# Self-attention QKV and gate projections moved to three-product float32r splits, with in-place weight splitting during the first batch

A Trainium2 kernel in raw Bass, reviewed for correctness before it was run.

## The reference

~~~python
import numpy as np
import jax
import jax.numpy as jnp
def _softmax(x, axis=-1):
    return jax.nn.softmax(x, axis=axis)
def _gelu(x):
    return jax.nn.gelu(x, approximate=True)
def _silu(x):
    return jax.nn.silu(x)
def _sigmoid(x):
    return jax.nn.sigmoid(x)
def _layernorm(x, axis=-1, eps=1e-05):
    m = jnp.mean(x, axis=axis, keepdims=True)
    v = jnp.var(x, axis=axis, keepdims=True)
    return (x - m) / jnp.sqrt(v + eps)
def _scatter_add(tgt, idx, src, axis=0):
    return tgt.at[idx].add(src)
def _segment_sum(src, seg, n):
    return jax.ops.segment_sum(src, seg, n)
kernel_name = 'mk_decoder_preln_d1_seqx_r4_be807f'
def setup_inputs(seed: int=0):
    np.random.seed(seed)
    _w = jnp.asarray
    def _rec_inputs():
        import jax
        import jax.numpy as jnp
        _rk = jax.random.key(seed)
        x = -0.0002928 + 1 * jax.random.normal(jax.random.fold_in(_rk, 1), (16, 256, 256), jnp.float32)
        _lenS = 256 - jax.random.randint(jax.random.fold_in(_rk, 7), (16,), 0, max(1, 256 // 4) + 1, jnp.int32)
        _lenS2 = 120 - jax.random.randint(jax.random.fold_in(_rk, 8), (16,), 0, max(1, 120 // 4) + 1, jnp.int32)
        _ctx_1024P = jax.random.normal(jax.random.fold_in(_rk, 11), (16, 16, 256), jnp.float32)
        _ctx_1024c = jax.random.dirichlet(jax.random.fold_in(_rk, 511), 0.3 * jnp.ones((16,), jnp.float32), (16, 120))
        _ctx_1024t = jnp.einsum('bsk,bkd->bsd', _ctx_1024c, _ctx_1024P)
        _ctx_1024t = _ctx_1024t * jax.lax.rsqrt(jnp.mean(jnp.square(_ctx_1024t)) + 1e-12) * 0.953939
        ctx_1024 = -1.39393e-06 + 0.999914 * (_ctx_1024t + 0.3 * jax.random.normal(jax.random.fold_in(_rk, 611), (16, 120, 256), jnp.float32))
        return (x, ctx_1024)
    x, ctx_1024 = _rec_inputs()
    def _L0_attn_setup():
        import jax, jax.numpy as jnp
        import numpy as np
        D_MODEL = 256
        LN_EPS = 1e-05
        DEN_EPS = 1e-06
        def _layer_norm(x, g, b):
            mu = jnp.mean(x, axis=-1, keepdims=True)
            var = jnp.mean(jnp.square(x - mu), axis=-1, keepdims=True)
            return (x - mu) * jax.lax.rsqrt(var + LN_EPS) * g + b
        key = jax.random.key(seed)
        ks = jax.random.split(key, 7)
        s = 1.0 / np.sqrt(D_MODEL)
        x = jax.random.normal(ks[0], (4, 512, D_MODEL), dtype=jnp.float32)
        qkv_w = jax.random.uniform(ks[1], (D_MODEL, 3 * D_MODEL), jnp.float32, -s, s)
        qkv_b = jax.random.uniform(ks[2], (3 * D_MODEL,), jnp.float32, -s, s)
        gate_w = jax.random.uniform(ks[3], (D_MODEL, D_MODEL), jnp.float32, -s, s)
        gate_b = jax.random.uniform(ks[4], (D_MODEL,), jnp.float32, -s, s)
        ln_g = jnp.ones((D_MODEL,), jnp.float32)
        ln_b = jnp.zeros((D_MODEL,), jnp.float32)
        return {'x': x, 'qkv_w': qkv_w, 'qkv_b': qkv_b, 'gate_w': gate_w, 'gate_b': gate_b, 'ln_g': ln_g, 'ln_b': ln_b}
    _L0_attn_all = _L0_attn_setup()
    _L0_attn_in = {k: v for k, v in _L0_attn_all.items() if k in ('qkv_w', 'qkv_b', 'gate_w', 'gate_b', 'ln_g', 'ln_b')}
    del _L0_attn_all
    def _L0_xattn_setup():
        import jax, jax.numpy as jnp
        import numpy as np
        D_MODEL = 256
        N_HEADS = 16
        D_KEYS = D_MODEL // N_HEADS
        key = jax.random.key(seed)
        ks = jax.random.split(key, 11)
        B, L, S = (2, 512, 512)
        inp = {'queries': jax.random.normal(ks[0], (B, L, D_MODEL), dtype=jnp.float32), 'keys': jax.random.normal(ks[1], (B, S, D_MODEL), dtype=jnp.float32), 'values': jax.random.normal(ks[2], (B, S, D_MODEL), dtype=jnp.float32), 'Wq': jax.random.normal(ks[3], (D_MODEL, D_MODEL), dtype=jnp.float32) / np.sqrt(D_MODEL), 'bq': jax.random.normal(ks[4], (D_MODEL,), dtype=jnp.float32) / np.sqrt(D_MODEL), 'Wk': jax.random.normal(ks[5], (D_MODEL, D_MODEL), dtype=jnp.float32) / np.sqrt(D_MODEL), 'bk': jax.random.normal(ks[6], (D_MODEL,), dtype=jnp.float32) / np.sqrt(D_MODEL), 'Wv': jax.random.normal(ks[7], (D_MODEL, D_MODEL), dtype=jnp.float32) / np.sqrt(D_MODEL), 'bv': jax.random.normal(ks[8], (D_MODEL,), dtype=jnp.float32) / np.sqrt(D_MODEL), 'Wo': jax.random.normal(ks[9], (D_MODEL, D_MODEL), dtype=jnp.float32) / np.sqrt(D_MODEL), 'bo': jax.random.normal(ks[10], (D_MODEL,), dtype=jnp.float32) / np.sqrt(D_MODEL)}
        return inp
    _L0_xattn_all = _L0_xattn_setup()
    _L0_xattn_in = {k: v for k, v in _L0_xattn_all.items() if k in ('Wq', 'bq', 'Wk', 'bk', 'Wv', 'bv', 'Wo', 'bo')}
    del _L0_xattn_all
    def _L0_ffn_setup():
        import jax, jax.numpy as jnp
        import numpy as np
        DIM = 256
        HIDDEN = 256
        NUM_EXPERTS = 8
        TOP_K = 2
        key = jax.random.key(seed)
        ks = jax.random.split(key, 8)
        std = 0.02
        x = jax.random.normal(ks[0], (2, 256, DIM), dtype=jnp.float32)
        gate_w = jax.random.normal(ks[1], (NUM_EXPERTS, DIM), dtype=jnp.float32) * std
        w1 = jax.random.normal(ks[2], (NUM_EXPERTS, DIM, HIDDEN), dtype=jnp.float32) * std
        w2 = jax.random.normal(ks[3], (NUM_EXPERTS, HIDDEN, DIM), dtype=jnp.float32) * std
        w3 = jax.random.normal(ks[4], (NUM_EXPERTS, DIM, HIDDEN), dtype=jnp.float32) * std
        w1s = jax.random.normal(ks[5], (1, DIM, HIDDEN), dtype=jnp.float32) * std
        w2s = jax.random.normal(ks[6], (1, HIDDEN, DIM), dtype=jnp.float32) * std
        w3s = jax.random.normal(ks[7], (1, DIM, HIDDEN), dtype=jnp.float32) * std
        return {'x': x, 'gate_w': gate_w, 'w1': w1, 'w2': w2, 'w3': w3, 'w1s': w1s, 'w2s': w2s, 'w3s': w3s}
    _L0_ffn_all = _L0_ffn_setup()
    _L0_ffn_in = {k: v for k, v in _L0_ffn_all.items() if k in ('gate_w', 'w1', 'w2', 'w3', 'w1s', 'w2s', 'w3s')}
    del _L0_ffn_all
    return {'x': x, 'ctx_1024': ctx_1024, 'L0_attn_qkv_w': _L0_attn_in['qkv_w'], 'L0_attn_qkv_b': _L0_attn_in['qkv_b'], 'L0_attn_gate_w': _L0_attn_in['gate_w'], 'L0_attn_gate_b': _L0_attn_in['gate_b'], 'L0_attn_ln_g': _L0_attn_in['ln_g'], 'L0_attn_ln_b': _L0_attn_in['ln_b'], 'L0_xattn_Wq': _L0_xattn_in['Wq'], 'L0_xattn_bq': _L0_xattn_in['bq'], 'L0_xattn_Wk': _L0_xattn_in['Wk'], 'L0_xattn_bk': _L0_xattn_in['bk'], 'L0_xattn_Wv': _L0_xattn_in['Wv'], 'L0_xattn_bv': _L0_xattn_in['bv'], 'L0_xattn_Wo': _L0_xattn_in['Wo'], 'L0_xattn_bo': _L0_xattn_in['bo'], 'L0_ffn_gate_w': _L0_ffn_in['gate_w'], 'L0_ffn_w1': _L0_ffn_in['w1'], 'L0_ffn_w2': _L0_ffn_in['w2'], 'L0_ffn_w3': _L0_ffn_in['w3'], 'L0_ffn_w1s': _L0_ffn_in['w1s'], 'L0_ffn_w2s': _L0_ffn_in['w2s'], 'L0_ffn_w3s': _L0_ffn_in['w3s']}
def reference(x, ctx_1024, L0_attn_qkv_w, L0_attn_qkv_b, L0_attn_gate_w, L0_attn_gate_b, L0_attn_ln_g, L0_attn_ln_b, L0_xattn_Wq, L0_xattn_bq, L0_xattn_Wk, L0_xattn_bk, L0_xattn_Wv, L0_xattn_bv, L0_xattn_Wo, L0_xattn_bo, L0_ffn_gate_w, L0_ffn_w1, L0_ffn_w2, L0_ffn_w3, L0_ffn_w1s, L0_ffn_w2s, L0_ffn_w3s):
    import jax
    import jax.numpy as jnp
    def _L0_attn_ref(x, qkv_w, qkv_b, gate_w, gate_b, ln_g, ln_b):
        import jax, jax.numpy as jnp
        import numpy as np
        D_MODEL = 256
        LN_EPS = 1e-05
        DEN_EPS = 1e-06
        def _layer_norm(x, g, b):
            mu = jnp.mean(x, axis=-1, keepdims=True)
            var = jnp.mean(jnp.square(x - mu), axis=-1, keepdims=True)
            return (x - mu) * jax.lax.rsqrt(var + LN_EPS) * g + b
        B, T, D = x.shape
        xn = _layer_norm(x, ln_g, ln_b)
        qkv = xn @ qkv_w + qkv_b
        q, k, v = jnp.split(qkv, 3, axis=-1)
        gate = jax.nn.sigmoid(xn @ gate_w + gate_b)
        k = k * gate
        q = jax.nn.elu(q) + 1.0
        k = jax.nn.elu(k) + 1.0
        attn = jnp.einsum('btd,bsd->bts', q, k)
        mask = jnp.tril(jnp.ones((T, T), dtype=attn.dtype))
        attn = attn * mask
        out_num = jnp.einsum('bts,bsd->btd', attn, v)
        k_cumsum = jnp.cumsum(k, axis=1)
        out_den = jnp.sum(q * k_cumsum, axis=-1, keepdims=True) + DEN_EPS
        return out_num / out_den
    def _L0_xattn_ref(queries, keys, values, Wq, bq, Wk, bk, Wv, bv, Wo, bo):
        import jax, jax.numpy as jnp
        import numpy as np
        D_MODEL = 256
        N_HEADS = 16
        D_KEYS = D_MODEL // N_HEADS
        B, L, _ = queries.shape
        S = keys.shape[1]
        H, E = (N_HEADS, D_KEYS)
        scale = E ** (-0.5)
        q = (queries @ Wq.T + bq).reshape(B, L, H, E)
        k = (keys @ Wk.T + bk).reshape(B, S, H, E)
        v = (values @ Wv.T + bv).reshape(B, S, H, E)
        scores = jnp.einsum('blhe,bshe->bhls', q, k)
        attn = jax.nn.softmax(scores * scale, axis=-1)
        out = jnp.einsum('bhls,bshe->blhe', attn, v).reshape(B, L, H * E)
        return out @ Wo.T + bo
    def _L0_ffn_ref(x, gate_w, w1, w2, w3, w1s, w2s, w3s):
        import jax, jax.numpy as jnp
        import numpy as np
        DIM = 256
        HIDDEN = 256
        NUM_EXPERTS = 8
        TOP_K = 2
        bs, slen, dim = x.shape
        xt = x.reshape(bs * slen, dim)
        logits = xt @ gate_w.T
        scores = jax.nn.softmax(logits.astype(jnp.float32), axis=1).astype(x.dtype)
        top_scores, sel = jax.lax.top_k(scores, TOP_K)
        sel_flat = sel.reshape(-1)
        order = jnp.argsort(sel_flat, stable=True)
        top_scores_sorted = top_scores.reshape(-1)[order]
        token_idx = order // TOP_K
        eid = sel_flat[order]
        routed_in = xt[token_idx] * top_scores_sorted[:, None]
        out_routed = jnp.zeros_like(routed_in)
        for e in range(NUM_EXPERTS):
            m = (eid == e)[:, None]
            xe = jnp.where(m, routed_in, 0.0)
            h = jax.nn.silu(xe @ w1[e]) * (xe @ w3[e])
            out_routed = out_routed + jnp.where(m, h @ w2[e], 0.0)
        hs = jax.nn.silu(xt @ w1s[0]) * (xt @ w3s[0])
        out = hs @ w2s[0]
        out = out.at[token_idx].add(out_routed)
        return out.reshape(bs, slen, dim)
    x = x + _L0_attn_ref(_layernorm(x, axis=-1), L0_attn_qkv_w, L0_attn_qkv_b, L0_attn_gate_w, L0_attn_gate_b, L0_attn_ln_g, L0_attn_ln_b)
    x = x + _L0_xattn_ref(_layernorm(x, axis=-1), ctx_1024, ctx_1024, L0_xattn_Wq, L0_xattn_bq, L0_xattn_Wk, L0_xattn_bk, L0_xattn_Wv, L0_xattn_bv, L0_xattn_Wo, L0_xattn_bo)
    x = x + _L0_ffn_ref(_layernorm(x, axis=-1), L0_ffn_gate_w, L0_ffn_w1, L0_ffn_w2, L0_ffn_w3, L0_ffn_w1s, L0_ffn_w2s, L0_ffn_w3s)
    return x
_drawn_inputs = setup_inputs
def setup_inputs(seed=0):
    import zlib
    import numpy as np
    out = dict(_drawn_inputs(seed))
    spreads = {'L0_attn_ln_g': (1.0, 0.6), 'L0_attn_ln_b': (0.0, 0.1)}
    factors = {'L0_attn_gate_w': 8.0,
     'L0_attn_gate_b': 8.0,
     'L0_xattn_bq': 4.574,
     'L0_xattn_bk': 8.0,
     'L0_ffn_gate_w': 8.0,
     'L0_ffn_w1': 8.0,
     'L0_ffn_w2': 8.0,
     'L0_ffn_w3': 8.0,
     'L0_ffn_w1s': 3.918,
     'L0_ffn_w2s': 3.872,
     'L0_ffn_w3s': 3.864}
    for name, (base, spread) in spreads.items():
        noise = np.random.default_rng([zlib.crc32(name.encode()), seed]).standard_normal(out[name].shape)
        drawn = base * np.exp(spread * noise) if base else spread * noise
        out[name] = jnp.asarray(drawn.astype(out[name].dtype))
    for name, factor in factors.items():
        out[name] = (out[name] * factor).astype(out[name].dtype)
    return out
~~~

## The kernel before

This version passed the check below.

Parts that the change does not touch are left out, as marked.

~~~python
from contextlib import ExitStack
import concourse.bass as bass
import numpy as np
from concourse import mybir
P = 128
ALU = mybir.AluOpType
ACT = mybir.ActivationFunctionType
AX = mybir.AxisListType
F32 = mybir.dt.float32
F32R = mybir.dt.float32r
BF16 = mybir.dt.bfloat16
I32 = mybir.dt.int32
U32 = mybir.dt.uint32
LN_EPS = 1e-5
DEN_EPS = 1e-6
TOP_K = 2
def decoder_layer_kernel(
    nc: bass.Bass,
    x: bass.AP,
    ctx_mem: bass.AP,
    w_qkv: bass.AP,
    b_qkv: bass.AP,
# ... lines 23 to 40 left out
):
    B, T, D = x.shape
    S = ctx_mem.shape[1]
    E = w13.shape[0]
    HEADS = 16
    HD = D // HEADS
    KC = D // P
    TT = T // P
    NT = B * TT
    HC = P // HD
    QH = HC // 2
    UNITS = TT * KC * 2
    SCALE = float(HD) ** -0.5
    REGION = B * T + P
    IDLE_ROW = E * REGION
    ROW = D + 1
    RESULTS = B * T * TOP_K
    EXPERT_TILES = TOP_K * NT + E
    PR = 4
    rows_in = nc.dram_tensor("rows_in", (IDLE_ROW + P, ROW), F32, kind="Internal").ap()
    rows_out = nc.dram_tensor("rows_out", (RESULTS, D), F32, kind="Internal").ap()
    with ExitStack() as ctx:
        def sb(name, shape, dt=F32):
            return ctx.enter_context(nc.sbuf_tensor(name, shape, dt))
        def sem(name):
            return ctx.enter_context(nc.semaphore(name))
        banks = [ctx.enter_context(nc.psum_tensor(f"bank{i}", [P, 512], F32)) for i in range(8)]
        A, BB, C, DD, EE, FF, GG, HH = banks
        def half(bank):
            return bank[:].rearrange("p (a n) -> p a n", a=2)
        router_sb = sb("router_sb", [P, KC, E])
# ... lines 72 to 133 left out
        base = sb("base", [P, E])
        posx = sb("posx", [P, TT, E])
        posm = sb("posm", [P, TT, TOP_K, E])
        pos_f = sb("pos_f", [P, TT, TOP_K])
        pos_cur = sb("pos_cur", [P, TT, TOP_K], I32)
        xs = sb("xs", [P, TT, TOP_K, ROW])
        dest = sb("dest", [P, TT, TOP_K])
        x3n_t = sb("x3n_t", [P, KC, T])
        sth = sb("sth", [P, KC, T])
        sh = sb("sh", [P, KC, T])
        ebase = sb("ebase", [P, E])
        pad_i = sb("pad_i", [1, E], I32)
        attention = ExitStack()
        def old(name, shape):
            return attention.enter_context(nc.sbuf_tensor(name, shape, F32))
        w13_sb = old("w13_sb", [P, E, KC, 2 * D])
        w2_sb = old("w2_sb", [P, E, KC, D])
        low_room = old("low_room", [P, 7 * KC * D + (PR * QH + KC * HC) * S + KC * D + HEADS * 2 * HD])
        room_used = 0
        def piece(*shape):
            nonlocal room_used
            n = int(np.prod(shape))
            names = "abcd"[:len(shape)]
            view = low_room[:, room_used:room_used + n].rearrange(
                f"p ({' '.join(names)}) -> p {' '.join(names)}", **dict(zip(names, shape)))
            room_used += n
            return view
        wqkv_sb = piece(KC, 3 * D)
        wg_sb, wq_sb, wk_sb, wv_sb = (piece(KC, D) for _ in range(4))
        free_1 = room_used
        pr = piece(PR, QH, S)
        k_blk = piece(KC, HC, S)
        free_2 = room_used
        wo_sb = piece(KC, D)
        v_pad = piece(HEADS // 2, 2, 2 * HD)[0:S]
        p_full = old("p_full", [P, HEADS, T])
        p_t = p_full[0:S]
        xn_t = old("xn_t", [P, KC, T])
        kg1 = old("kg1", [P, KC, T])
        z1 = old("z1", [P, TT, D])
        z2 = old("z2", [P, TT, D])
        q_t, k_t = q1, kg1
        attention.close()
        raw = ExitStack()
        for name, t in (("w13_hi", w13_sb), ("w2_hi", w2_sb)):
            raw.enter_context(nc.sbuf_tensor(name + "_place", list(t.shape), F32))
        w13_raw = raw.enter_context(nc.sbuf_tensor("w13_raw", [P, E, KC, 2 * D], F32))
        raw.enter_context(nc.sbuf_tensor("room_rest", [P, low_room.shape[1] - E * KC * 2 * D], F32))
        w2_raw = raw.enter_context(nc.sbuf_tensor("w2_raw", [P, E, KC, D], F32))
        raw.close()
        w13_hi = sb("w13_hi", [P, E, KC, 2 * D], F32R)
        w2_hi = sb("w2_hi", [P, E, KC, D], F32R)
        w13_lo = sb("w13_lo", [P, E, KC, 2 * D], F32R)
        sb("room_rest_lo", [P, low_room.shape[1] - E * KC * 2 * D])
        w2_lo = sb("w2_lo", [P, E, KC, D], F32R)
        xe_hi, eh_hi, xe_lo, eh_lo = (sb(n, [P, 2, KC, P], F32R) for n in ("xe_hi", "eh_hi", "xe_lo", "eh_lo"))
# ... lines 190 to 200 left out
        ROUND = 4
        ROUNDS = (EXPERT_TILES - 5) // ROUND
# ... lines 203 to 215 left out
        GOT = 4
# ... lines 217 to 229 left out
        ctxt_s, k2_s, kblk_s, vpad_s, stats2_s, mv2_s, var2_s, rstd2_s, z2_s, z2t_s, q2t_s = (
            sem(n) for n in ("ctxt_s", "k2_s", "kblk_s", "vpad_s", "stats2_s", "mv2_s", "var2_s", "rstd2_s", "z2_s",
                             "z2t_s", "q2t_s"))
        max_s, sub_s, exp_s, pt_s, rec_s, ot_s, xb_s, x3_s = (
            sem(n) for n in ("max_s", "sub_s", "exp_s", "pt_s", "rec_s", "ot_s", "xb_s", "x3_s"))
        stats3_s, mv3_s, var3_s, rstd3_s, z3_s, z3t_p, x3t_s, lgt_p, lgt_s, lg_p, lg_s = (
            sem(n) for n in ("stats3_s", "mv3_s", "var3_s", "rstd3_s", "z3_s", "z3t_p", "x3t_s", "lgt_p", "lgt_s",
                             "lg_p", "lg_s"))
        top_s, topi_s, topf_s, diff_s, ediff_s, esum_s, erec_s, score_s, pick_s, pickb_s, rank_p = (
            sem(n) for n in ("top_s", "topi_s", "topf_s", "diff_s", "ediff_s", "esum_s", "erec_s", "score_s", "pick_s",
                             "pickb_s", "rank_p"))
        posx_s, base_s, posm_s, posf_s, pos_s, xs_s, scattered = (
            sem(n) for n in ("posx_s", "base_s", "posm_s", "posf_s", "pos_s", "xs_s", "scattered"))
        base0_s, vones_s, padi_s, padded, idle_in, tab_step, tab_s = (
            sem(n) for n in ("base0_s", "vones_s", "padi_s", "padded", "idle_in", "tab_step", "tab_s"))
        shared_in, w2_in = sem("shared_in"), sem("w2_in")
        xe_in = [sem("xe_in0"), sem("xe_in1")]
        ey_out = [sem("ey_out0"), sem("ey_out1")]
        xet_p, xet_s, h_p, eth_s, eu_s, eh_s, eht_p, eht_s, ey_p, ey_s, dest_s = (
            sem(n) for n in ("xet_p", "xet_s", "h_p", "eth_s", "eu_s", "eh_s", "eht_p", "eht_s", "ey_p", "ey_s",
                             "dest_s"))
        a_p, b_p, sth_s, su_s, sh_s, sy_p, x4_s = (
            sem(n) for n in ("a_p", "b_p", "sth_s", "su_s", "sh_s", "sy_p", "x4_s"))
        xdest_s, dstep_s, sum1_s, fin_s, fin_out, dest0_s = (
            sem(n) for n in ("xdest_s", "dstep_s", "sum1_s", "fin_s", "fin_out", "dest0_s"))
        raw_in = [sem(f"raw_in{k}") for k in range(4)]
        cols_p, cols_s, rows_b_in, w_self_in = (sem(n) for n in ("cols_p", "cols_s", "rows_b_in", "w_self_in"))
        hi_s, lo_s, lo_pool_s, xlo_s, hlo_s = (sem(n) for n in ("hi_s", "lo_s", "lo_pool_s", "xlo_s", "hlo_s"))
        got_in = [sem(f"got_in{k}") for k in range(GOT)]
        x_v = x.rearrange("b (j p) d -> b p j d", p=P)
        out_v = out.rearrange("b (j p) d -> b p j d", p=P)
        got_v = rows_out.rearrange("(b j p k) d -> b p j k d", j=TT, p=P, k=TOP_K)
        self_weights = ((wg_sb, w_gate), (wqkv_sb, w_qkv))
        weights = ((wk_sb, wk_t), (wv_sb, wv_t), (wq_sb, wq_t), (wo_sb, wo_t),
                   (router_sb, router_t))
        shared_weights = ((w13s_sb, w13s), (w2s_sb, w2s))
        vectors = (ln_g, ln_b, b_qkv[0:2 * D], b_gate, bq, bk, bk)
        rows = ((bv_row, b_qkv[2 * D:3 * D]), (bv2_row, bv), (bo_row, bo))
        N_COLS = 16 * len(vectors)
        N_CONST = 14
        block = ctx.enter_context(nc.Block())
        def after(eng, s, count):
            if not isinstance(count, int) or count > 0:
                eng.wait_ge(s, count)
        def apart(eng):
            eng.nop(nofuse=True)
        @block.sync
        def _(sp):
# ... lines 278 to 290 left out
            load_batch(1)
            sp.dma_start(w13_sb[:], w13.rearrange("e (c p) n -> p e c n", p=P)).then_inc(exp_w_in, 16)
            sp.dma_start(w2_sb[:], w2.rearrange("e (c p) n -> p e c n", p=P)).then_inc(exp_w_in, 16)
            with sp.Fori(2, B) as b:
                load_batch(b)
# ... lines 296 to 328 left out
        def _(act):
            k = 0
            for v in vectors:
                n = v.shape[0] // D
                act.dma_start(vec_rows[k:k + n, :], v.rearrange("(a d) -> a d", a=n)).then_inc(cols_in, 16)
                k += n
            for dst, v in rows:
                act.dma_start(dst[:], v.rearrange("(a d) -> a d", a=1).to_broadcast([P, D])).then_inc(rows_b_in, 16)
            act.wait_ge(cols_s, 1)
            HI = ([(w13_hi[:, e], w13_sb[:, e]) for e in range(E)] +
                  [(w2_hi[:, e:e + 2], w2_sb[:, e:e + 2]) for e in range(0, E, 2)])
            def high_parts(k):
                if k == 0:
                    act.wait_ge(exp_w_in, 32)
                for hi, w in HI[4 * k:4 * k + 4]:
                    act.copy(hi, w).then_inc(hi_s, 1)
            def norm_t(b):
                act.wait_ge(z1t_p, b + 1)
                after(act, v_p, b)
                for c in range(KC):
                    i = act.activation(xn_t[:, c, :], half(A)[:, c, :], ACT.Identity,
                                       bias=cols[:, B_, c:c + 1], scale=cols[:, G_, c:c + 1])
                i.then_inc(xnt_s, 1)
            def gate_tanh(b):
                act.wait_ge(gate_p, b + 1)
                for c in range(KC):
                    i = act.activation(th[:, c, :], half(A)[:, c, :], ACT.Tanh, bias=cols2[:, 1, c:c + 1], scale=0.5)
                i.then_inc(th_s, 1)
                act.wait_ge(th_s, b + 1)
                after(act, kg_s, b)
                act.activation(gate[:], th[:], ACT.Identity, bias=cols2[:, 3, 0:1], scale=0.5).then_inc(gate_s, 1)
            def q_exp(b):
                act.wait_ge(q_p, b + 1)
                after(act, qt_s, b)
                after(act, sc_p, b)
                for c in range(KC):
                    act.activation(eq[:, c, :], half(A)[:, c, :], ACT.Exp, bias=cols[:, BQ, c:c + 1])
                for c in range(KC):
                    i = act.activation(q1[:, c, :], half(A)[:, c, :], ACT.Identity, bias=cols2[:, 0, c:c + 1])
                i.then_inc(q1_s, 1)
            def k_exp(b):
# ... lines 370 to 372 left out
            def ctx_copy(b):
                act.wait_ge(ctxt_p, b + 1)
                after(act, v2_p, b)
                act.copy(ctx_t[:].rearrange("p c s -> p (c s)"), A[:, 0:KC * S]).then_inc(ctxt_s, 1)
            def k2_bias(b):
                act.wait_ge(k2_p, b + 1)
# ... lines 379 to 382 left out
            def z2_copy(b):
                act.wait_ge(z2t_p, b + 1)
                after(act, q2_p, b)
                act.copy(z2_t[:], half(BB)).then_inc(z2t_s, 1)
            def q2_scale(b):
                act.wait_ge(q2_p, b + 1)
# ... lines 389 to 396 left out
            def p_copy(b, u):
# ... lines 398 to 402 left out
                act.copy(p_t[:, h0:h0 + QH, j * P:(j + 1) * P],
                         bank[0:S, :].rearrange("s (h t) -> s h t", h=QH)).then_inc(pt_s, 1)
            def x3_copy(b):
                act.wait_ge(z3t_p, b + 1)
                after(act, b_p, b)
                act.copy(x3n_t[:], half(C)).then_inc(x3t_s, 1)
            def scale_rows(b):
                act.wait_ge(score_s, b + 1)
# ... lines 411 to 415 left out
            def shared_tanh(b):
                act.wait_ge(a_p, b + 1)
                after(act, sh_s, b)
                act.activation(sth[:], half(EE), ACT.Tanh, scale=0.5).then_inc(sth_s, 1)
            def router_exp(b):
                act.wait_ge(diff_s, b + 1)
                after(act, score_s, b)
                act.activation(ediff[:], diff[:], ACT.Exp).then_inc(ediff_s, 1)
            def turn(i, has1, has2, has3, more1, has4=True):
                j, l = i - 1, i - 2
                if has1:
                    ctx_copy(i)
                if isinstance(i, int) and 1 <= i < 4:
                    high_parts(i - 1)
                for u in range(UNITS + 1):
                    if has1 and u == 3:
                        q_exp(i)
                    if has1 and u == UNITS - 1:
                        z2_copy(i)
                    if has2 and u < UNITS:
                        soft_exp(j, u)
                    if has1 and u == 0:
                        gate_tanh(i)
                    if has1 and u == 1:
                        k2_bias(i)
                    if has3 and u == 5:
                        x3_copy(l)
                    if has2 and 2 <= u < UNITS:
                        p_copy(j, u - 2)
                    if has1 and u == 1:
                        k_exp(i)
                    if more1 and u == 6:
                        norm_t(i + 1)
                if has3:
                    router_exp(l)
                if has2:
                    p_copy(j, UNITS - 2)
                if has3:
                    shared_tanh(l)
                if has1:
                    q2_scale(i)
                if has2:
                    p_copy(j, UNITS - 1)
                if has3:
                    scale_rows(l)
            norm_t(0)
            act.wait_ge(cols_ready, 4)
            for i in range(4):
                turn(i, True, i >= 1, i >= 2, True, i >= 3)
            with act.Fori(4, B - 1) as i:
                turn(i, True, True, True, True)
            turn(B - 1, True, True, True, False)
            turn(B, False, True, True, False)
            turn(B + 1, False, False, True, False)
            turn(B + 2, False, False, False, False)
            def tile_copy_x(n, s):
                act.wait_ge(xet_p, n + 1)
                after(act, h_p, n - 1)
                act.copy(dest_all[:, bass.ds(n, 1)], xe[:, s, D:D + 1])
                after(act, xlo_s, n - 1)
                act.copy(xe_hi[:, s], (A, BB)[s][:, 0:D].rearrange("p (c t) -> p c t", c=KC)).then_inc(xet_s, 1)
            def tile_tanh(n, s):
                act.wait_ge(h_p, n + 1)
                after(act, eu_s, n - 1)
                act.activation(eth[:, s, :], (C, DD)[s][:, 0:D], ACT.Tanh, scale=0.5).then_inc(eth_s, 1)
            def tile_copy_h(n, s):
                act.wait_ge(eht_p, n + 1)
                after(act, ey_p, n - 1)
                after(act, hlo_s, n - 1)
                act.copy(eh_hi[:, s], (EE, FF)[s][:, 0:D].rearrange("p (c t) -> p c t", c=KC)).then_inc(eht_s, 1)
            def tile_step(n, s, ahead3=True, ahead2=True):
                if ahead3:
# ... lines 488 to 511 left out
        def _(pool):
# ... lines 513 to 546 left out
            g.affine_select(out=head_mask[:], in_=head_mask[:], compare_op=ALU.is_ge, fill=0.0, base=HD - 1,
                            pattern=[[HD, HC]], channel_multiplier=-1).then_inc(const, 1)
            pool.wait_ge(const, 1)
            g.dma_start(rows_in[IDLE_ROW:IDLE_ROW + P, :], pad_rows[:]).then_inc(idle_in, 16)
            def rstd(b, mv, mv_s, var, var_s, out_, out_s, twice, readers):
                pool.wait_ge(mv_s, b + 1)
                apart(pool)
                scale, offset = (1.0 + LN_EPS, LN_EPS * LN_EPS) if twice else (1.0, LN_EPS)
                g.tensor_scalar(var[:], mv[:, :, 1], scale, offset, ALU.mult, ALU.add).then_inc(var_s, 1)
                pool.wait_ge(var_s, b + 1)
                after(pool, readers, b)
                g.tensor_tensor(out_[:], var[:], minus_half[:], ALU.pow).then_inc(out_s, 1)
            def k_blocks(b, c):
                pool.wait_ge(k2_s, b + 1)
                after(pool, s_p, UNITS * b - UNITS // KC * (KC - 1 - c))
                g.tensor_tensor(k_blk[:, c], k2[:, c:c + 1, :].to_broadcast([P, HC, S]),
                                head_mask[:].rearrange("p (h a) -> p h a", a=1).to_broadcast([P, HC, S]),
                                ALU.mult).then_inc(kblk_s, 1)
            def residual_bias(b):
                pool.wait_ge(x2_s, b + 1)
                pool.wait_ge(z2_s, b + 1)
                x2 = x_all[:, bass.ds(b * TT, TT), :]
                g.tensor_tensor(x2, x2,
                                bo_row[:].rearrange("p (a d) -> p a d", a=1).to_broadcast([P, TT, D]),
                                ALU.add).then_inc(xb_s, 1)
# ... lines 572 to 589 left out
            def turn(i, has1, has2, has3, more1, has4=True):
                j, l = i - 1, i - 2
                if isinstance(i, int) and i == B + 1:
                    pool.wait_ge(hi_s, 4 * len(low_pieces))
                    pool.wait_ge(raw_in[1], 16)
                    es = low_pieces[1]
                    g.tensor_tensor(w13_lo[:, es], w13_raw[:, es], w13_hi[:, es], ALU.subtract).then_inc(lo_pool_s, 1)
                if more1:
                    rstd(i + 1, mv1, mv1_s, var1, var1_s, rstd1, rstd1_s, True, z1_s)
                if has2:
                    residual_bias(j)
                if has3:
                    rstd(l, mv3, mv3_s, var3, var3_s, rstd3, rstd3_s, False, z3_s)
                if has1:
                    k_blocks(i, 0)
                    rstd(i, mv2, mv2_s, var2, var2_s, rstd2, rstd2_s, False, z2_s)
                    k_blocks(i, 1)
                if has3:
                    mark_rows(l)
                    scatter(l)
            rstd(0, mv1, mv1_s, var1, var1_s, rstd1, rstd1_s, True, z1_s)
            pool.wait_ge(rows_b_in, 16 * len(rows))
            pool.wait_ge(cols_s, 1)
            apart(pool)
            g.memset(cols2[:, 3, :], 0.5).then_inc(cols_ready, 1)
            g.tensor_scalar(cols2[:, 0, :], cols[:, BQ, :], 1.0, None, ALU.add).then_inc(cols_ready, 1)
            g.tensor_scalar(cols2[:, 1, :], cols[:, BG, :], 0.5, None, ALU.mult).then_inc(cols_ready, 1)
            g.tensor_scalar(cols2[:, 2, :], cols[:, BQ2, :], SCALE, None, ALU.mult).then_inc(cols_ready, 1)
            for i in range(4):
                turn(i, True, i >= 1, i >= 2, True, i >= 3)
            with pool.Fori(4, B - 1) as i:
                turn(i, True, True, True, True)
# ... lines 622 to 643 left out
        def _(pe):
            def project(bank, w, c0, src, n=T):
                for m in range(KC):
                    for c in range(KC):
                        i = pe.matmul(half(bank)[:, m, 0:n], w[:, c, c0 + m * P:c0 + (m + 1) * P], src[:, c, 0:n],
                                      start=(c == 0), stop=(c == KC - 1))
                return i
            def project_rows(bank, src, w, c0):
                for j in range(TT):
                    for c in range(KC):
                        i = pe.matmul(half(bank)[:, j, :], src[:, c, j * P:(j + 1) * P], w[:, c, c0:c0 + D],
                                      start=(c == 0), stop=(c == KC - 1))
                return i
            def turn_tiles(bank, src):
                for j in range(TT):
                    for c in range(KC):
                        i = pe.transpose(half(bank)[:, c, j * P:(j + 1) * P], src[:, j, c * P:(c + 1) * P], ident[:])
                return i
            def z1_turn(b):
                pe.wait_ge(z1_s, b + 1)
                after(pe, x2_s, b)
                turn_tiles(A, z1).then_inc(z1t_p, 1)
            def gate_proj(b):
                pe.wait_ge(xnt_s, b + 1)
                pe.wait_ge(ctxt_s, b + 1)
                project(A, wg_sb, 0, xn_t).then_inc(gate_p, 1)
            def k_proj(b):
                if not isinstance(b, int) or b >= 2:
                    pe.wait_ge(rec_s, b - 1)
                elif b == 1:
                    pe.wait_ge(q2t_s, 1)
                project(DD, wqkv_sb, D, xn_t).then_inc(k_p, 1)
            def q_proj(b):
                pe.wait_ge(th_s, b + 1)
                project(A, wqkv_sb, 0, xn_t).then_inc(q_p, 1)
            def v_proj(b):
                pe.wait_ge(k2_s, b + 1)
                project_rows(BB, xn_t, wqkv_sb, 2 * D).then_inc(v_p, 1)
            def scores(b):
                pe.wait_ge(kt_s, b + 1)
                pe.wait_ge(qt_s, b + 1)
                pe.wait_ge(v_s, b + 1)
                for s0, t0, o0 in ((0, 0, 0), (1, 1, 2)):
                    n = T - t0 * P
                    for c in range(KC):
                        i = pe.matmul(BB[:, o0 * P:o0 * P + n], k_t[:, c, s0 * P:(s0 + 1) * P], q_t[:, c, t0 * P:T],
                                      start=(c == 0), stop=(c == KC - 1))
                i.then_inc(sc_p, 1)
            def values(b):
                pe.wait_ge(at_s, b + 1)
# ... lines 694 to 696 left out
                pe.wait_ge(q1_s, b + 1)
                pe.matmul(DD[:, 0:D + 1], at[:, 0, :], v_ext[:, 0, :], start=True, stop=True)
                pe.matmul(A[:, 0:D + 1], at[:, 1, :], v_ext[:, 0, :], start=True, stop=False)
                pe.matmul(A[:, 0:D + 1], at[:, 2, :], v_ext[:, 1, :], start=False, stop=True).then_inc(av_p, 1)
            def ctx_turn(b):
                pe.wait_ge(ctx_in, 16 * (b + 1))
                pe.wait_ge(xnt_s, b + 1)
                for c in range(KC):
                    i = pe.transpose(A[:, c * S:(c + 1) * S], ctx_sb[:, c * P:(c + 1) * P], ident[0:S, 0:S])
                i.then_inc(ctxt_p, 1)
            def k2_proj(b):
                pe.wait_ge(ctxt_s, b + 1)
                after(pe, vpad_s, b)
                project(BB, wk_sb, 0, ctx_t, S).then_inc(k2_p, 1)
            def v2_proj(b):
                pe.wait_ge(z2t_s, b + 1)
# ... lines 713 to 715 left out
            def z2_turn(b):
                pe.wait_ge(z2_s, b + 1)
                pe.wait_ge(at_s, b + 1)
                turn_tiles(BB, z2).then_inc(z2t_p, 1)
            def q2_proj(b):
                pe.wait_ge(z2t_s, b + 1)
                pe.wait_ge(x2_s, b + 1)
                project(DD, wq_sb, 0, z2_t).then_inc(q2_p, 1)
            def head_scores(b, u):
                c, j, h0 = u // 4, (u // 2) % 2, (u % 2) * QH
# ... lines 726 to 741 left out
            def head_values(b):
                pe.wait_ge(vpad_s, b + 1)
                pe.wait_ge(pt_s, UNITS * (b + 1))
                if not isinstance(b, int) or b + 2 <= B:
                    pe.wait_ge(q2t_s, b + 2 if not isinstance(b, int) else min(b + 2, B))
                if isinstance(b, int):
                    after(pe, x4_s, b - 1)
# ... lines 749 to 759 left out
            def out_proj(b):
                pe.wait_ge(ot_s, b + 1)
                project_rows(C, o_t, wo_sb, 0).then_inc(y_p, 1)
            def z3_turn(b):
                pe.wait_ge(z3_s, b + 1)
# ... lines 765 to 777 left out
            def ranks(b):
# ... lines 779 to 784 left out
                pe.matmul(C[:, 2 * E:3 * E], ones_b[:], pick_b[:, 1, :], start=False, stop=True).then_inc(rank_p, 1)
            def shared_up(b, bank, w0, done):
                pe.wait_ge(x3t_s, b + 1)
                last = 1 if bank is EE else 0
                pe.wait_ge(sub_s, (UNITS * (b + 2) if not isinstance(b, int) else UNITS * min(b + 2, B)) - last)
                for m in range(KC):
                    for c in range(KC):
# ... lines 792 to 794 left out
            def shared_down(b):
                pe.wait_ge(sh_s, b + 1)
                pe.wait_ge(kg_s, b + 4 if not isinstance(b, int) else min(b + 4, B))
                if isinstance(b, int):
                    pe.wait_ge(rec_s, min(b + 2, B))
                project_rows(DD, sh, w2s_sb, 0).then_inc(sy_p, 1)
            def turn(i, has1, has2, has3, more1, has4=True):
                j, l = i - 1, i - 2
                if has2:
# ... lines 804 to 808 left out
                for u in range(UNITS + 1):
# ... lines 810 to 813 left out
                    if isinstance(i, int) and i == 0 and u == 1:
                        pe.wait_ge(w_in, 16 * len(weights))
                    if has1 and u == 1:
                        k2_proj(i)
# ... lines 818 to 859 left out
            i.then_inc(cols_p, 1)
            pe.wait_ge(w_self_in, 16 * len(self_weights))
            for i in range(4):
                turn(i, True, i >= 1, i >= 2, True, i >= 3)
# ... lines 864 to 872 left out
            pe.wait_ge(x4_s, B)
            pe.wait_ge(hi_s, len(low_pieces) * 4)
            pe.wait_ge(lo_pool_s, 1)
            pe.wait_ge(lo_s, len(low_pieces) - 1)
            def split_product(out_, x_hi, x_lo, w_hi, w_lo, e):
                steps = [(c, a, w) for c in range(KC) for a, w in ((x_hi, w_hi), (x_hi, w_lo), (x_lo, w_hi))]
                for k, (c, a, w) in enumerate(steps):
# ... lines 880 to 890 left out
            def tile_up(n, s, e):
                pe.wait_ge(xlo_s, n + 1)
                after(pe, eh_s, n - 1)
                split_product((C, DD)[s][:], xe_hi[:, s], xe_lo[:, s], w13_hi, w13_lo, e).then_inc(h_p, 1)
            def tile_turn_h(n, s):
                pe.wait_ge(eh_s, n + 1)
# ... lines 897 to 900 left out
            def tile_down(n, s, e):
                pe.wait_ge(hlo_s, n + 1)
                after(pe, ey_s, n - 1)
                split_product((GG, HH)[s][:, 0:D], eh_hi[:, s], eh_lo[:, s], w2_hi, w2_lo, e).then_inc(ey_p, 1)
            def tile_step(n, s, ahead3=True, ahead2=True, behind=True, e_up=None, e_down=None):
                if isinstance(n, int):
# ... lines 907 to 920 left out
            tile_step(0, 0, behind=False)
            pe.wait_ge(lo_s, len(low_pieces))
            tile_step(1, 1)
            with pe.Fori(0, ROUNDS) as m:
# ... lines 925 to 932 left out
        def _(dve):
# ... lines 934 to 956 left out
            def k_gated(b):
                dve.wait_ge(k_p, b + 1)
                dve.wait_ge(gate_s, b + 1)
                after(dve, ek_s, b)
# ... lines 961 to 978 left out
            def v_bias(b):
                dve.wait_ge(v_p, b + 1)
                after(dve, av_p, b)
                dve.tensor_tensor(v_ext[:, :, 0:D], half(BB),
# ... lines 983 to 1017 left out
            def soft_shift(b, u):
                bank = (EE, FF)[u % 2][:, 0:QH * S].rearrange("p (h s) -> p h s", h=QH)
                dve.wait_ge(s_p, UNITS * b + u + 1)
                dve.tensor_reduce(mx[:, u % 2, :], bank, AX.X, ALU.max).then_inc(max_s, 1)
                dve.wait_ge(max_s, UNITS * b + u + 1)
                after(dve, pt_p, UNITS * b + u + 1 - PR)
                dve.tensor_tensor(pr[:, u % PR], bank,
                                  mx[:, u % 2, :].rearrange("p (h a) -> p h a", a=1).to_broadcast([P, QH, S]),
                                  ALU.subtract).then_inc(sub_s, 1)
            def soft_divide(b):
                dve.wait_ge(den2_p, b + 1)
                after(dve, y_p, b)
                dve.reciprocal(o_t[:], half(DD)).then_inc(rec_s, 1)
                dve.wait_ge(rec_s, b + 1)
                dve.wait_ge(o_p, b + 1)
                dve.tensor_tensor(o_t[:], half(C), o_t[:], ALU.mult).then_inc(ot_s, 1)
            def residual2(b):
                dve.wait_ge(y_p, b + 1)
                dve.wait_ge(xb_s, b + 1)
                x2 = x_all[:, bass.ds(b * TT, TT), :]
                dve.tensor_tensor(x2, half(C), x2, ALU.add).then_inc(x3_s, 1)
            def moments3(b):
                dve.wait_ge(x3_s, b + 1)
# ... lines 1041 to 1049 left out
            def choose(b):
# ... lines 1051 to 1064 left out
                dve.tensor_tensor(diff[:, :, E:E + TOP_K], top[:, :, 0:TOP_K],
                                  top[:, :, 0:1].to_broadcast([P, TT, TOP_K]), ALU.subtract).then_inc(diff_s, 1)
                dve.wait_ge(topi_s, b + 1)
                dve.tensor_copy(top_f[:], top_i[:, :, 0:TOP_K]).then_inc(topf_s, 1)
# ... lines 1069 to 1113 left out
            def residual3(b):
                dve.wait_ge(sy_p, b + 1)
                x3 = x_all[:, bass.ds(b * TT, TT), :]
                dve.tensor_tensor(x3, half(DD), x3, ALU.add).then_inc(x4_s, 1)
            def turn(i, has1, has2, has3, more1, has4=True):
                j, l = i - 1, i - 2
                if has3:
                    soft_divide(l)
                if has2:
                    v_place(j)
                for u in range(UNITS):
                    if has2:
                        soft_shift(j, u)
                    if more1 and u == 0:
                        moments1(i + 1)
                    if has1 and u == 1:
                        k_gated(i)
                        k_plus(i)
                    if has3 and u == 2:
                        residual2(l)
                        moments3(l)
                    if u == 3:
                        if more1:
                            norm1(i + 1)
                        if has1:
                            q_elu(i)
                            k_elu(i)
                        if has3:
                            norm3(l)
                        if has1:
                            v_bias(i)
                    if has1 and u == 4:
                        mask(i)
                    if has4 and u == 4:
                        residual3(i - 3)
                    if has1 and u == 5:
                        residual1(i)
                        moments2(i)
                    if has3 and u == 6:
                        logits_copy(l)
                    if has1 and u == 6:
                        norm2(i)
                if has3:
                    choose(l)
                    score_rows(l)
# ... lines 1159 to 1161 left out
            def low_parts(k):
                dve.wait_ge(hi_s, 4 * len(low_pieces))
                dve.wait_ge(raw_in[k], 16)
                es = low_pieces[k]
                dve.tensor_tensor(w13_lo[:, es], w13_raw[:, es], w13_hi[:, es], ALU.subtract).then_inc(lo_s, 1)
            dve.wait_ge(const, 1)
            dve.tensor_copy(base[:], ebase[:]).then_inc(base0_s, 1)
# ... lines 1169 to 1173 left out
            dve.wait_ge(cols_s, 1)
            dve.wait_ge(rows_b_in, 16 * len(rows))
            for i in range(4):
                turn(i, True, i >= 1, i >= 2, True, i >= 3)
# ... lines 1178 to 1184 left out
            dve.tensor_copy(pad_i[:], base[0:1, :]).then_inc(padi_s, 1)
            dve.tensor_tensor(cnt[:], base[:], ebase[:], ALU.subtract).then_inc(tab_step, 1)
            dve.wait_ge(tab_step, 1)
            dve.tensor_scalar(tiles_i[:], cnt[:], 1.0 / P, 0.5 - 0.5 / P, ALU.mult, ALU.add).then_inc(tab_step, 1)
# ... lines 1189 to 1207 left out
            dve.tensor_reduce(tile_r[:], past_c, AX.X, ALU.add).then_inc(tab_step, 1)
            dve.tensor_scalar(tab_e[:], tile_e[:], float(E - 1), None, ALU.min).then_inc(tab_step, 1)
            dve.wait_ge(tab_step, t0 + 5)
            dve.scalar_tensor_tensor(out=tile_r[:], in0=iota_t[:], scalar=float(P), in1=tile_r[:], op0=ALU.mult,
# ... lines 1212 to 1222 left out
            dve.tensor_copy(tab_round[:], round_sum[:])
            dve.tensor_scalar(tab_r[:], tile_r[:], float(IDLE_ROW), None, ALU.min).then_inc(tab_s, 1)
            turn(B + 2, False, False, False, False)
            def tile_low_x(n, s):
                dve.wait_ge(xet_s, n + 1)
                after(dve, h_p, n - 1)
                dve.tensor_tensor(xe_lo[:, s], (A, BB)[s][:, 0:D].rearrange("p (c t) -> p c t", c=KC), xe_hi[:, s],
                                  ALU.subtract).then_inc(xlo_s, 1)
            def tile_low_h(n, s):
                dve.wait_ge(eht_s, n + 1)
                after(dve, ey_p, n - 1)
                dve.tensor_tensor(eh_lo[:, s], (EE, FF)[s][:, 0:D].rearrange("p (c t) -> p c t", c=KC), eh_hi[:, s],
                                  ALU.subtract).then_inc(hlo_s, 1)
            def tile_silu(n, s):
                bank = (C, DD)[s]
# ... lines 1238 to 1290 left out
def kernel(**inputs):
# ... lines 1292 to 1316 left out
    for name, a in args:
        arrays[f"in_{name}"] = a
        aps.append(nc.dram_tensor(f"in_{name}", a.shape, _mybir.dt.from_np(a.dtype), kind="ExternalInput").ap())
    shape = inputs["x"].shape
    aps.append(nc.dram_tensor("out_0", shape, _mybir.dt.float32, kind="ExternalOutput").ap())
# ... lines 1322 to 1325 left out
~~~

## The change

The self-attention projections for batches 1 to 15 are to run as float32r matmuls on high and low parts (hi·hi + hi·lo + lo·hi), replacing the fp32 matmuls at nearly the same precision. Batch 0 still uses the raw weights. While it runs, ScalarE and VectorE build `self_lo`, and ScalarE then rounds the weights in place into `self_hi`, which lies over `wqkv_sb` and `wg_sb`. For each later batch ScalarE makes `xn_hi` and GpSimd makes `xn_lo` at the end of the preceding turn.

~~~diff
--- before.py
+++ after.py
@@ -142,8 +142,11 @@
         sth = sb("sth", [P, KC, T])
         sh = sb("sh", [P, KC, T])
         ebase = sb("ebase", [P, E])
         pad_i = sb("pad_i", [1, E], I32)
+        self_lo = sb("self_lo", [P, KC * 4 * D], F32R)
+        xn_hi = sb("xn_hi", [P, KC, T], F32R)
+        xn_lo = sb("xn_lo", [P, KC, T], F32R)
         attention = ExitStack()
         def old(name, shape):
             return attention.enter_context(nc.sbuf_tensor(name, shape, F32))
         w13_sb = old("w13_sb", [P, E, KC, 2 * D])
@@ -157,8 +160,9 @@
             view = low_room[:, room_used:room_used + n].rearrange(
                 f"p ({' '.join(names)}) -> p {' '.join(names)}", **dict(zip(names, shape)))
             room_used += n
             return view
+        room_first = (KC * 3 * D, KC * D)
         wqkv_sb = piece(KC, 3 * D)
         wg_sb, wq_sb, wk_sb, wv_sb = (piece(KC, D) for _ in range(4))
         free_1 = room_used
         pr = piece(PR, QH, S)
@@ -173,8 +177,16 @@
         z1 = old("z1", [P, TT, D])
         z2 = old("z2", [P, TT, D])
         q_t, k_t = q1, kg1
         attention.close()
+        high = ExitStack()
+        for name, t in (("w13_hi", w13_sb), ("w2_hi", w2_sb)):
+            high.enter_context(nc.sbuf_tensor(name + "_place2", list(t.shape), F32))
+        self_hi = high.enter_context(nc.sbuf_tensor("self_hi", [P, KC * 4 * D], F32R))
+        high.close()
+        assert room_first == (KC * 3 * D, KC * D)
+        wqkv_hi, wqkv_lo = (t[:, 0:KC * 3 * D].rearrange("p (c n) -> p c n", c=KC) for t in (self_hi, self_lo))
+        wg_hi, wg_lo = (t[:, KC * 3 * D:].rearrange("p (c n) -> p c n", c=KC) for t in (self_hi, self_lo))
         raw = ExitStack()
         for name, t in (("w13_hi", w13_sb), ("w2_hi", w2_sb)):
             raw.enter_context(nc.sbuf_tensor(name + "_place", list(t.shape), F32))
         w13_raw = raw.enter_context(nc.sbuf_tensor("w13_raw", [P, E, KC, 2 * D], F32))
@@ -252,8 +264,10 @@
             sem(n) for n in ("a_p", "b_p", "sth_s", "su_s", "sh_s", "sy_p", "x4_s"))
         xdest_s, dstep_s, sum1_s, fin_s, fin_out, dest0_s = (
             sem(n) for n in ("xdest_s", "dstep_s", "sum1_s", "fin_s", "fin_out", "dest0_s"))
         raw_in = [sem(f"raw_in{k}") for k in range(4)]
+        self1_s, self_lo_s, self_hi_s, xnh_s, xnl_s = (
+            sem(n) for n in ("self1_s", "self_lo_s", "self_hi_s", "xnh_s", "xnl_s"))
         cols_p, cols_s, rows_b_in, w_self_in = (sem(n) for n in ("cols_p", "cols_s", "rows_b_in", "w_self_in"))
         hi_s, lo_s, lo_pool_s, xlo_s, hlo_s = (sem(n) for n in ("hi_s", "lo_s", "lo_pool_s", "xlo_s", "hlo_s"))
         got_in = [sem(f"got_in{k}") for k in range(GOT)]
         x_v = x.rearrange("b (j p) d -> b p j d", p=P)
@@ -343,13 +357,18 @@
                 for hi, w in HI[4 * k:4 * k + 4]:
                     act.copy(hi, w).then_inc(hi_s, 1)
             def norm_t(b):
                 act.wait_ge(z1t_p, b + 1)
-                after(act, v_p, b)
+                after(act, v_p, min(b, 1) if isinstance(b, int) else 1)
+                after(act, xnl_s, b - 1)
                 for c in range(KC):
                     i = act.activation(xn_t[:, c, :], half(A)[:, c, :], ACT.Identity,
                                        bias=cols[:, B_, c:c + 1], scale=cols[:, G_, c:c + 1])
                 i.then_inc(xnt_s, 1)
+            def high_x(b):
+                act.wait_ge(xnt_s, b + 1)
+                after(act, v_p, b)
+                act.copy(xn_hi[:], xn_t[:]).then_inc(xnh_s, 1)
             def gate_tanh(b):
                 act.wait_ge(gate_p, b + 1)
                 for c in range(KC):
                     i = act.activation(th[:, c, :], half(A)[:, c, :], ACT.Tanh, bias=cols2[:, 1, c:c + 1], scale=0.5)
@@ -429,8 +448,16 @@
                     high_parts(i - 1)
                 for u in range(UNITS + 1):
                     if has1 and u == 3:
                         q_exp(i)
+                    if isinstance(i, int) and i == 0:
+                        w_self = low_room[:, 0:KC * 4 * D]
+                        if u == 2:
+                            act.copy(self_lo[:], w_self).then_inc(self1_s, 1)
+                        if u == 5:
+                            act.wait_ge(v_p, 1)
+                            act.wait_ge(self_lo_s, 1)
+                            act.copy(self_hi[:], w_self).then_inc(self_hi_s, 1)
                     if has1 and u == UNITS - 1:
                         z2_copy(i)
                     if has2 and u < UNITS:
                         soft_exp(j, u)
@@ -455,8 +482,10 @@
                 if has1:
                     q2_scale(i)
                 if has2:
                     p_copy(j, UNITS - 1)
+                if more1:
+                    high_x(i + 1)
                 if has3:
                     scale_rows(l)
             norm_t(0)
             act.wait_ge(cols_ready, 4)
@@ -555,8 +584,12 @@
                 g.tensor_scalar(var[:], mv[:, :, 1], scale, offset, ALU.mult, ALU.add).then_inc(var_s, 1)
                 pool.wait_ge(var_s, b + 1)
                 after(pool, readers, b)
                 g.tensor_tensor(out_[:], var[:], minus_half[:], ALU.pow).then_inc(out_s, 1)
+            def low_x(b):
+                pool.wait_ge(xnh_s, b)
+                after(pool, v_p, b)
+                g.tensor_tensor(xn_lo[:], xn_t[:], xn_hi[:], ALU.subtract).then_inc(xnl_s, 1)
             def k_blocks(b, c):
                 pool.wait_ge(k2_s, b + 1)
                 after(pool, s_p, UNITS * b - UNITS // KC * (KC - 1 - c))
                 g.tensor_tensor(k_blk[:, c], k2[:, c:c + 1, :].to_broadcast([P, HC, S]),
@@ -605,8 +638,11 @@
                     rstd(i, mv2, mv2_s, var2, var2_s, rstd2, rstd2_s, False, z2_s)
                     k_blocks(i, 1)
                 if has3:
                     mark_rows(l)
+                if more1:
+                    low_x(i + 1)
+                if has3:
                     scatter(l)
             rstd(0, mv1, mv1_s, var1, var1_s, rstd1, rstd1_s, True, z1_s)
             pool.wait_ge(rows_b_in, 16 * len(rows))
             pool.wait_ge(cols_s, 1)
@@ -653,8 +689,24 @@
                     for c in range(KC):
                         i = pe.matmul(half(bank)[:, j, :], src[:, c, j * P:(j + 1) * P], w[:, c, c0:c0 + D],
                                       start=(c == 0), stop=(c == KC - 1))
                 return i
+            def split_project(bank, w_hi, w_lo, c0):
+                steps = [(c, w, x) for c in range(KC) for w, x in ((w_hi, xn_hi), (w_hi, xn_lo), (w_lo, xn_hi))]
+                for m in range(KC):
+                    for k, (c, w, x_) in enumerate(steps):
+                        i = pe.matmul(half(bank)[:, m, :], w[:, c, c0 + m * P:c0 + (m + 1) * P], x_[:, c, :],
+                                      start=(k == 0), stop=(k == len(steps) - 1))
+                return i
+            def split_project_rows(bank, w_hi, w_lo, c0):
+                steps = [(c, x, w) for c in range(KC) for x, w in ((xn_hi, w_hi), (xn_hi, w_lo), (xn_lo, w_hi))]
+                for j in range(TT):
+                    for k, (c, x_, w) in enumerate(steps):
+                        i = pe.matmul(half(bank)[:, j, :], x_[:, c, j * P:(j + 1) * P], w[:, c, c0:c0 + D],
+                                      start=(k == 0), stop=(k == len(steps) - 1))
+                return i
+            def whole(b):
+                return isinstance(b, int) and b == 0
             def turn_tiles(bank, src):
                 for j in range(TT):
                     for c in range(KC):
                         i = pe.transpose(half(bank)[:, c, j * P:(j + 1) * P], src[:, j, c * P:(c + 1) * P], ident[:])
@@ -665,21 +717,31 @@
                 turn_tiles(A, z1).then_inc(z1t_p, 1)
             def gate_proj(b):
                 pe.wait_ge(xnt_s, b + 1)
                 pe.wait_ge(ctxt_s, b + 1)
-                project(A, wg_sb, 0, xn_t).then_inc(gate_p, 1)
+                if whole(b):
+                    i = project(A, wg_sb, 0, xn_t)
+                else:
+                    pe.wait_ge(self_hi_s, 1)
+                    pe.wait_ge(xnl_s, b)
+                    i = split_project(A, wg_hi, wg_lo, 0)
+                i.then_inc(gate_p, 1)
             def k_proj(b):
                 if not isinstance(b, int) or b >= 2:
                     pe.wait_ge(rec_s, b - 1)
                 elif b == 1:
                     pe.wait_ge(q2t_s, 1)
-                project(DD, wqkv_sb, D, xn_t).then_inc(k_p, 1)
+                i = project(DD, wqkv_sb, D, xn_t) if whole(b) else split_project(DD, wqkv_hi, wqkv_lo, D)
+                i.then_inc(k_p, 1)
             def q_proj(b):
                 pe.wait_ge(th_s, b + 1)
-                project(A, wqkv_sb, 0, xn_t).then_inc(q_p, 1)
+                i = project(A, wqkv_sb, 0, xn_t) if whole(b) else split_project(A, wqkv_hi, wqkv_lo, 0)
+                i.then_inc(q_p, 1)
             def v_proj(b):
                 pe.wait_ge(k2_s, b + 1)
-                project_rows(BB, xn_t, wqkv_sb, 2 * D).then_inc(v_p, 1)
+                i = (project_rows(BB, xn_t, wqkv_sb, 2 * D) if whole(b) else
+                     split_project_rows(BB, wqkv_hi, wqkv_lo, 2 * D))
+                i.then_inc(v_p, 1)
             def scores(b):
                 pe.wait_ge(kt_s, b + 1)
                 pe.wait_ge(qt_s, b + 1)
                 pe.wait_ge(v_s, b + 1)
@@ -1141,8 +1203,12 @@
                         if has3:
                             norm3(l)
                         if has1:
                             v_bias(i)
+                        if isinstance(i, int) and i == 0:
+                            dve.wait_ge(self1_s, 1)
+                            dve.tensor_tensor(self_lo[:], low_room[:, 0:KC * 4 * D], self_lo[:],
+                                              ALU.subtract).then_inc(self_lo_s, 1)
                     if has1 and u == 4:
                         mask(i)
                     if has4 and u == 4:
                         residual3(i - 3)
~~~

## The check

The check is the build for the chip, then a run in the instruction-level simulator with its race detector on. The run must end, and the outputs must be finite and agree with the reference within bounds. The ways it can end:

A. it passes
B. a data race: two accesses to the same memory (SBUF, PSUM or DRAM) that nothing orders, a PSUM bank conflict among them
C. a semaphore race: a wait that different increments can meet, or an increment or clear that is not ordered with a wait and can change what the wait sees
D. deadlock or hang: instructions wait on each other for ever, whether the build finds the cycle, the simulator stops, or the run times out
E. NaN or inf turns up in an output or on the way
F. wrong values: finite, but they differ from the reference by more than the check allows
G. a read of memory that was never written or still holds another tile's data, or an access out of bounds
H. the build refuses the kernel: no space, an operand or instruction that the hardware rules do not allow, or a check of the builder such as low-precision accumulation
I. the chip stops the program with an error

## The review, before the run

**Weights split in place (turn 0).** `self_hi` follows two placeholders the size of `w13_sb` and `w2_sb`, so it starts where `low_room` starts. `wqkv_sb` takes columns 0..1535 and `wg_sb` 1536..2047. The `wqkv_hi`/`wg_hi` views cut at the same points with the same `(c n)` order.

ScalarE's first read of `low_room` follows `gate_tanh(0)`. That waits on `gate_p`, which PE raises only after `w_self_in` reaches 32, so the weight load is ordered. The chain is ScalarE copy → `self1_s` → VectorE subtract → `self_lo_s` → ScalarE copy into `self_hi` → `self_hi_s` → PE. Before overwriting, ScalarE waits `v_p` ≥ 1. It has also passed the `gate_p` and `q_p` waits and run `k_exp(0)`, so batch 0's fp32 projections are finished with the raw weights. Safe.

**`xn_t`.** `norm_t(b)` now waits `v_p` ≥ 1 and `xnl_s` ≥ b-1. From batch 1 the visible readers are `high_x` and `low_x`. `low_x(b-1)` is increment b-1 of `xnl_s` and itself follows `high_x(b-1)`. Batch 0's PE reads are covered by `v_p` ≥ 1. The later alias `xe_hi` is ordered through `xnl_s` → PE → ScalarE.

**`xn_hi`, `xn_lo`.** `high_x(b)` waits `xnt_s` ≥ b+1 and `v_p` ≥ b; `low_x(b)` waits `xnh_s` ≥ b and `v_p` ≥ b. PE's reads for batch b-1 end at increment b of `v_p`. `gate_proj(b)` waits `xnl_s` ≥ b.

**Counts.** `more1` is true for turns 0..14, so `xnh_s` and `xnl_s` each reach 15. The largest PE wait is 15, and `norm_t(15)` needs 14. Each new semaphore has one producing engine.

**Deadlock.** In turn 0, ScalarE at u=5 needs `self_lo_s`. VectorE issues it at u=3 after `v_bias(0)`, which needs only ScalarE work from u≤3. In turn i, `high_x(i+1)` needs `v_p` from PE's turn i. `low_x(i+1)` sits before `scatter(l)`, so it does not inherit that routine's waits. What precedes it on GpSimd (`k_blocks(i,1)` at `s_p` ≥ 8i, `rstd`, `mark_rows(l)`) appears to need only turn-i work or earlier. `gate_proj(i+1)` already depended on ScalarE's turn-i tail through `ctxt_s`. No cycle found.

**PSUM.** The same banks and outer waits are used. Each group is six matmuls, start on the first and stop on the last, and the two groups in a bank run one after the other. Per the Trainium skill's "PSUM — Partial Sum Buffer", a starting matmul clears status bits and not data, so the finished first half survives.

**Reload of `low_room`.** The raw expert weights land on `self_hi` later. Its last PE read still ends at `v_p` = 16, as the raw weights' did, so the unshown waits should still hold.

**Dtypes and numerics.** ScalarE F32R copies, and F32/F32R subtracts with F32R output on VectorE and GpSimd, already exist for `w13`. The subtract into `self_lo` is elementwise, so in-place is fine. Only lo·lo is dropped; the error should be near fp32 rounding, making a router flip unlikely.

**Space.** `self_lo` adds 8 KiB per partition, and `xn_hi` and `xn_lo` 2 KiB each: 12 KiB permanent. `self_hi` adds nothing. The full allocation list is not shown, so this cannot be closed by arithmetic. Five more semaphores look affordable.

**Least trusted place.** `k_proj(b)` has no wait of its own on `xnl_s` or `self_hi_s`; it relies on `gate_proj(b)` coming earlier in PE's stream. The turn body is partly hidden, and `ctx_turn` also waits `xnt_s`, so the old code alone does not prove the order. ScalarE runs `gate_tanh` at u=0 and `k_exp` at u=1, and the definitions follow gate, k, q, which points to the needed order. `q_proj` is safe through `th_s`. `v_proj` is last, because `v_p` guarded `xn_t` before.

Chances: A 0.80, B 0.05, C 0.01, D 0.04, E 0.01, F 0.02, G 0.01, H 0.05, I 0.01.

Forecast: A

## The result

The version passed the check.

## Which parts matter

Each of these was run through the same check:

- the change without its part at lines 669 to 1145 (from `project(A, wg_sb, 0, xn_t).then_inc(gate_p, 1)`) of the kernel before: deadlocked ("DeadlockException: Deadlock detected! / simulate(): machine quiescent with 10 timeline(s) still parked — deadlock: /   core 0 I-1123: parked on SemWait { wait: SyncWait { sync_type: semaphore, id: 236, ant_name: Some("xnh_s"), wait_mode: sem_ge_imm, wait_value: Some(1), wait_reg: None }, receive_overhead_ns: 8 }")

## Why

**The in-place weight split.** `self_hi` lies over the fp32 weights: 2048 columns, namely `wqkv_sb` (1536) and then `wg_sb` (512). Three steps must happen in order, the last of them after batch 0's projections have finished with the raw words.

- In turn 0, ScalarE copies the weights into `self_lo` at u == 2 and raises `self1_s`.
- VectorE subtracts at u == 3 and raises `self_lo_s`.
- ScalarE waits `act.wait_ge(v_p, 1)` and `act.wait_ge(self_lo_s, 1)` at u == 5, and only then overwrites the weights.

Both high parts are ScalarE copies of the same unchanged words into F32R, so `self_lo` is the remainder of exactly what `self_hi` holds. Overwriting before the subtraction would lose the low part and give wrong values or a race (not run).

**What the run with a part left out shows.** The removed range, lines 669 to 1145, takes away the four projections' new forms. It also takes away the VectorE subtraction, inserted before line 1145, which holds the only increment of `self_lo_s`.

ScalarE's turn 0 has the wait on `self_lo_s` at u == 5, and `high_x(1)` only after the unit loop. GpSimd's turn 0 reaches `low_x(1)`, which executes `pool.wait_ge(xnh_s, b)` with b = 1. So GpSimd waits for ScalarE's `high_x(1)`, and ScalarE stands earlier in its own stream at `self_lo_s`. The message names `xnh_s` with value 1, which fits. ScalarE's own parked line is not in the printed text, so that link is read from the code.

**The activations.** `high_x(b)` and `low_x(b)` both wait `v_p` ≥ b. If `v_proj` is the last of the four projections in PE's stream, which the printed lines do not show, PE has then finished batch b-1's split products before `xn_hi` or `xn_lo` is rewritten. `gate_proj(b)` waits `xnl_s` ≥ b. Since `low_x(b)` waited `xnh_s` ≥ b, that one wait covers both halves.

With `more1` true in turns 0 to 14, both counters reach 15, the largest value waited for. A wait of b + 1 in `gate_proj` would have hung already in batch 1 (not run): it asks for 2, `low_x(2)` needs `high_x(2)`, and that stands behind `gate_tanh(1)`, which waits for `gate_proj(1)`.

**The early rewrite of `xn_t`.** For b ≥ 1, besides its wait on `z1t_p`, `norm_t(b)` now needs `v_p` ≥ 1, where it needed `v_p` ≥ b, plus `xnl_s` ≥ b-1. For b ≥ 2 the second wait is already implied. `gate_tanh(b-1)` precedes `norm_t(b)` on ScalarE and waits for `gate_proj(b-1)`, which itself waited `xnl_s` ≥ b-1.

**PSUM groups.** Two groups share each bank. `split_project` runs all six matmuls of one half before starting the other. Putting the half loop inside would let the second start clear the first group's status bits mid-sum (not run).

**Not settled.** The only part-run removes the projections and the subtraction together, so it tests neither the accuracy of the split nor any single wait on `xnl_s`, `xnh_s` or `v_p`. The pass shows that the error of the split, the dropped lo·lo term included, stays within bounds in the simulator, but not by how much. The order of `k_proj` after `gate_proj`, the place of `v_proj` as last of the four, and the reload of `low_room` with raw expert weights, rest on lines left out above and on the clean race check.

## On a chip

Nothing shown states how the chip rounds into float32r or how exact its float32r products are, so the accuracy of the hi/lo split on silicon remains open. The two ScalarE copies must round alike there too; that requirement rests on the code alone.

## The review in hindsight

The forecast was right. The deciding step was the turn-0 trace: "ScalarE at u=5 needs `self_lo_s`. VectorE issues it at u=3 after `v_bias(0)`, which needs only ScalarE work from u≤3." That is one of the new dependencies between engines, and the run with the subtraction (and the new projections) removed hangs in a way that fits it.

The counts (15 increments, largest wait 15) and the column cuts of `self_hi` also hold from the printed code. The space question, which the review left open for want of the full allocation list, is settled by the build.

The place it trusted least, `k_proj` leaning on `gate_proj`, could not be closed from the printed lines. The clean race check supports the order it inferred from ScalarE's u=0 and u=1 calls.

One point could have been sharper. It listed the `xnl_s` wait in `norm_t` as part of the protection of `xn_t`. It did not see that `gate_tanh(b-1)` already carries the same order for b ≥ 2. That does not change the result.

## What to carry to other kernels

When a buffer is split in place across engines, write out the chain copy, subtract, overwrite with each engine's program position, and check that no step's increment lies behind a later step's wait. If one link's only increment is missing, the engine reported as parked may be one step removed: here the printed wait was on `xnh_s`, while by the code the missing increment was `self_lo_s`. Where two accumulation groups share a PSUM bank and quadrants and each has its own start, finish one before starting the next, because a start clears the status bits of the whole bank over the quadrants written, though not the data.
